# First version of a hand-synchronised five-engine Swin block: shifted-window attention, two layer norms and GELU MLP, pipelined over eight image pairs

A Trainium2 kernel in raw Bass, reviewed for correctness before it was run.

## The reference

~~~python
import numpy as np
import jax
import jax.numpy as jnp
def _softmax(x, axis=-1):
    return jax.nn.softmax(x, axis=axis)
def _gelu(x):
    return jax.nn.gelu(x, approximate=True)
def _silu(x):
    return jax.nn.silu(x)
def _sigmoid(x):
    return jax.nn.sigmoid(x)
def _layernorm(x, axis=-1, eps=1e-05):
    m = jnp.mean(x, axis=axis, keepdims=True)
    v = jnp.var(x, axis=axis, keepdims=True)
    return (x - m) / jnp.sqrt(v + eps)
def _scatter_add(tgt, idx, src, axis=0):
    return tgt.at[idx].add(src)
def _segment_sum(src, seg, n):
    return jax.ops.segment_sum(src, seg, n)
kernel_name = 'mk_conv_seq_d1_conv_nchw256_r4_8aa79f'
def setup_inputs(seed: int=0):
    np.random.seed(seed)
    _w = jnp.asarray
    def _rec_inputs():
        import jax
        import jax.numpy as jnp
        _gk = jax.random.key(seed)
        x = -0.0003929 + 0.9999 * jax.random.normal(jax.random.fold_in(_gk, 1), (16, 64, 16, 16), jnp.float32)
        return x
    x = _rec_inputs()
    def _L0_conv_setup():
        import jax, jax.numpy as jnp
        import numpy as np
        C = 64
        HEADS = 8
        WIN = 8
        SHIFT = 4
        HIDDEN = int(C * 4.0)
        EPS = 1e-06
        def _ln2d(x, g, b):
            mu = jnp.mean(x, axis=1, keepdims=True)
            var = jnp.mean(jnp.square(x - mu), axis=1, keepdims=True)
            xh = (x - mu) * jax.lax.rsqrt(var + EPS)
            return xh * g[None, :, None, None] + b[None, :, None, None]
        def _window_partition(x, win):
            b, c, h, w = x.shape
            x = x.reshape(b, c, h // win, win, w // win, win)
            x = jnp.transpose(x, (0, 2, 4, 3, 5, 1))
            return x.reshape(-1, win * win, c)
        def _window_reverse(windows, win, h, w, b):
            c = windows.shape[-1]
            x = windows.reshape(b, h // win, w // win, win, win, c)
            x = jnp.transpose(x, (0, 5, 1, 3, 2, 4))
            return x.reshape(b, c, h, w)
        def _mha(x, in_w, in_b, out_w, out_b):
            nw, L, c = x.shape
            dh = c // HEADS
            qkv = x @ in_w.T + in_b
            q, k, v = jnp.split(qkv, 3, axis=-1)
            reshape_h = lambda t: t.reshape(nw, L, HEADS, dh).transpose(0, 2, 1, 3)
            q, k, v = (reshape_h(q), reshape_h(k), reshape_h(v))
            scores = jnp.einsum('nhid,nhjd->nhij', q, k) / jnp.sqrt(jnp.float32(dh)).astype(x.dtype)
            attn = jax.nn.softmax(scores, axis=-1)
            out = jnp.einsum('nhij,nhjd->nhid', attn, v)
            out = out.transpose(0, 2, 1, 3).reshape(nw, L, c)
            return out @ out_w.T + out_b
        key = jax.random.key(seed)
        ks = jax.random.split(key, 16)
        s = lambda fan: 1.0 / np.sqrt(fan)
        return {'x': jax.random.normal(ks[0], (16, C, 16, 16), jnp.float32), 'norm1_g': jnp.ones((C,), jnp.float32), 'norm1_b': jnp.zeros((C,), jnp.float32), 'in_w': jax.random.normal(ks[1], (3 * C, C), jnp.float32) * s(C), 'in_b': jnp.zeros((3 * C,), jnp.float32), 'out_w': jax.random.normal(ks[2], (C, C), jnp.float32) * s(C), 'out_b': jnp.zeros((C,), jnp.float32), 'proj_w': jax.random.normal(ks[3], (C, C), jnp.float32) * s(C), 'proj_b': jnp.zeros((C,), jnp.float32), 'norm2_g': jnp.ones((C,), jnp.float32), 'norm2_b': jnp.zeros((C,), jnp.float32), 'fc1_w': jax.random.normal(ks[4], (HIDDEN, C), jnp.float32) * s(C), 'fc1_b': jnp.zeros((HIDDEN,), jnp.float32), 'fc2_w': jax.random.normal(ks[5], (C, HIDDEN), jnp.float32) * s(HIDDEN), 'fc2_b': jnp.zeros((C,), jnp.float32)}
    _L0_conv_all = _L0_conv_setup()
    _L0_conv_in = {k: v for k, v in _L0_conv_all.items() if k in ('norm1_g', 'norm1_b', 'in_w', 'in_b', 'out_w', 'out_b', 'proj_w', 'proj_b', 'norm2_g', 'norm2_b', 'fc1_w', 'fc1_b', 'fc2_w', 'fc2_b')}
    del _L0_conv_all
    return {'x': x, 'L0_conv_norm1_g': _L0_conv_in['norm1_g'], 'L0_conv_norm1_b': _L0_conv_in['norm1_b'], 'L0_conv_in_w': _L0_conv_in['in_w'], 'L0_conv_in_b': _L0_conv_in['in_b'], 'L0_conv_out_w': _L0_conv_in['out_w'], 'L0_conv_out_b': _L0_conv_in['out_b'], 'L0_conv_proj_w': _L0_conv_in['proj_w'], 'L0_conv_proj_b': _L0_conv_in['proj_b'], 'L0_conv_norm2_g': _L0_conv_in['norm2_g'], 'L0_conv_norm2_b': _L0_conv_in['norm2_b'], 'L0_conv_fc1_w': _L0_conv_in['fc1_w'], 'L0_conv_fc1_b': _L0_conv_in['fc1_b'], 'L0_conv_fc2_w': _L0_conv_in['fc2_w'], 'L0_conv_fc2_b': _L0_conv_in['fc2_b']}
def reference(x, L0_conv_norm1_g, L0_conv_norm1_b, L0_conv_in_w, L0_conv_in_b, L0_conv_out_w, L0_conv_out_b, L0_conv_proj_w, L0_conv_proj_b, L0_conv_norm2_g, L0_conv_norm2_b, L0_conv_fc1_w, L0_conv_fc1_b, L0_conv_fc2_w, L0_conv_fc2_b):
    import jax
    import jax.numpy as jnp
    def _L0_conv_ref(x, norm1_g, norm1_b, in_w, in_b, out_w, out_b, proj_w, proj_b, norm2_g, norm2_b, fc1_w, fc1_b, fc2_w, fc2_b):
        import jax, jax.numpy as jnp
        import numpy as np
        C = 64
        HEADS = 8
        WIN = 8
        SHIFT = 4
        HIDDEN = int(C * 4.0)
        EPS = 1e-06
        def _ln2d(x, g, b):
            mu = jnp.mean(x, axis=1, keepdims=True)
            var = jnp.mean(jnp.square(x - mu), axis=1, keepdims=True)
            xh = (x - mu) * jax.lax.rsqrt(var + EPS)
            return xh * g[None, :, None, None] + b[None, :, None, None]
        def _window_partition(x, win):
            b, c, h, w = x.shape
            x = x.reshape(b, c, h // win, win, w // win, win)
            x = jnp.transpose(x, (0, 2, 4, 3, 5, 1))
            return x.reshape(-1, win * win, c)
        def _window_reverse(windows, win, h, w, b):
            c = windows.shape[-1]
            x = windows.reshape(b, h // win, w // win, win, win, c)
            x = jnp.transpose(x, (0, 5, 1, 3, 2, 4))
            return x.reshape(b, c, h, w)
        def _mha(x, in_w, in_b, out_w, out_b):
            nw, L, c = x.shape
            dh = c // HEADS
            qkv = x @ in_w.T + in_b
            q, k, v = jnp.split(qkv, 3, axis=-1)
            reshape_h = lambda t: t.reshape(nw, L, HEADS, dh).transpose(0, 2, 1, 3)
            q, k, v = (reshape_h(q), reshape_h(k), reshape_h(v))
            scores = jnp.einsum('nhid,nhjd->nhij', q, k) / jnp.sqrt(jnp.float32(dh)).astype(x.dtype)
            attn = jax.nn.softmax(scores, axis=-1)
            out = jnp.einsum('nhij,nhjd->nhid', attn, v)
            out = out.transpose(0, 2, 1, 3).reshape(nw, L, c)
            return out @ out_w.T + out_b
        shortcut = x
        xn = _ln2d(x, norm1_g, norm1_b)
        b, c, h, w = xn.shape
        win = min(WIN, h, w)
        pad_h = (win - h % win) % win
        pad_w = (win - w % win) % win
        if pad_h or pad_w:
            xn = jnp.pad(xn, ((0, 0), (0, 0), (0, pad_h), (0, pad_w)))
        hp, wp = (xn.shape[2], xn.shape[3])
        shifted = 0 < SHIFT < win
        if shifted:
            xn = jnp.roll(xn, shift=(-SHIFT, -SHIFT), axis=(2, 3))
        windows = _window_partition(xn, win)
        attn_out = _mha(windows, in_w, in_b, out_w, out_b)
        attn_out = attn_out @ proj_w.T + proj_b
        y = _window_reverse(attn_out, win, hp, wp, b)
        if shifted:
            y = jnp.roll(y, shift=(SHIFT, SHIFT), axis=(2, 3))
        if pad_h or pad_w:
            y = y[:, :, :h, :w]
        y = shortcut + y
        z = _ln2d(y, norm2_g, norm2_b)
        z = jnp.einsum('bchw,oc->bohw', z, fc1_w) + fc1_b[None, :, None, None]
        z = jax.nn.gelu(z, approximate=False)
        z = jnp.einsum('bchw,oc->bohw', z, fc2_w) + fc2_b[None, :, None, None]
        return y + z
    def _gn(v, G=32, eps=1e-05):
        B_, C_, H_, W_ = v.shape
        g = v.reshape(B_, G, C_ // G, H_, W_)
        m = jnp.mean(g, axis=(2, 3, 4), keepdims=True)
        s = jnp.var(g, axis=(2, 3, 4), keepdims=True)
        return ((g - m) / jnp.sqrt(s + eps)).reshape(v.shape)
    def _ln_c(v, eps=1e-06):
        m = jnp.mean(v, axis=1, keepdims=True)
        s = jnp.var(v, axis=1, keepdims=True)
        return (v - m) / jnp.sqrt(s + eps)
    def _ln_t(v, eps=1e-05):
        m = jnp.mean(v, axis=-1, keepdims=True)
        s = jnp.var(v, axis=-1, keepdims=True)
        return (v - m) / jnp.sqrt(s + eps)
    def _to_tokens(v):
        B_, C_, H_, W_ = v.shape
        return v.reshape(B_, C_, H_ * W_).transpose(0, 2, 1)
    def _from_tokens(t, like):
        B_, C_, H_, W_ = like.shape
        return t.transpose(0, 2, 1).reshape(B_, C_, H_, W_)
    x = _L0_conv_ref(x, L0_conv_norm1_g, L0_conv_norm1_b, L0_conv_in_w, L0_conv_in_b, L0_conv_out_w, L0_conv_out_b, L0_conv_proj_w, L0_conv_proj_b, L0_conv_norm2_g, L0_conv_norm2_b, L0_conv_fc1_w, L0_conv_fc1_b, L0_conv_fc2_w, L0_conv_fc2_b)
    return x
_drawn_inputs = setup_inputs
def setup_inputs(seed=0):
    import zlib
    import numpy as np
    out = dict(_drawn_inputs(seed))
    spreads = {'L0_conv_norm1_g': (1.0, 0.2),
     'L0_conv_norm1_b': (0.0, 0.1),
     'L0_conv_in_b': (0.0, 0.1),
     'L0_conv_out_b': (0.0, 0.1),
     'L0_conv_proj_b': (0.0, 0.1),
     'L0_conv_norm2_g': (1.0, 0.2),
     'L0_conv_norm2_b': (0.0, 0.1),
     'L0_conv_fc1_b': (0.0, 0.1),
     'L0_conv_fc2_b': (0.0, 0.1)}
    factors = {}
    for name, (base, spread) in spreads.items():
        noise = np.random.default_rng([zlib.crc32(name.encode()), seed]).standard_normal(out[name].shape)
        drawn = base * np.exp(spread * noise) if base else spread * noise
        out[name] = jnp.asarray(drawn.astype(out[name].dtype))
    for name, factor in factors.items():
        out[name] = (out[name] * factor).astype(out[name].dtype)
    return out
~~~

## The kernel

A first version; none has passed the check yet.

The kernel runs the whole block on one core in fp32. Two images sit side by side on the partitions, eight tiles are software-pipelined across all engines, and every dependency is an explicit semaphore. Norm gains and biases, and the product of the two output projections, are folded into the weights on chip. Block-diagonal queries and head-masked keys give all eight heads' scores in one matmul. The MLP runs at the end in four 512-column steps, with double-buffered results stored as each step finishes.

~~~python
from contextlib import ExitStack
import numpy as np
import concourse.bass as bass
from concourse import mybir
F32 = mybir.dt.float32
ALU = mybir.AluOpType
ACT = mybir.ActivationFunctionType
AX = mybir.AxisListType
B, C, HH, WW = 16, 64, 16, 16
WIN, SHIFT = 8, 4
HEADS = 8
D = C // HEADS
HIDDEN = 4 * C
EPS = 1e-6
P = 128
TOK = HH * WW
TILES = B // 2
L = WIN * WIN
PAIRS = TOK // L
BLK = TOK // P
GRP = BLK * 2
M2 = HIDDEN // P
STEP = 2 * TOK
STEPS = TILES // 2
ALL = TILES * TOK
NV = 12
G1, B1, BQ, OUTB, PROJB, G2, B2, FC2B, FC1B = 0, 1, 2, 5, 6, 7, 8, 9, 10
NM = 12
EARLY = P + NM + NV + 3 * C
LATE = P + HIDDEN + M2 * C + 2 * P
def swin_block_kernel(nc, x_tok_d, x_ch_d, early_d, late_d, out_d):
    ctx = ExitStack()
    with ctx:
        def sb(name, shape):
            return ctx.enter_context(nc.sbuf_tensor(name, shape, F32))
        def bank(name):
            return ctx.enter_context(nc.psum_tensor(name, [P, 512], F32))
        def sem(name):
            return ctx.enter_context(nc.semaphore(name))
        x_tok = sb("x_tok", [P, ALL])
        x_ch = sb("x_ch", [P, ALL])
        early = sb("early", [P, EARLY])
        late = sb("late", [P, LATE])
        ident = early[:, 0:P]
        half_mask = early[:, P:P + 2]
        head_mask = early[:, P + 2:P + 2 + HEADS]
        row_mask = early[:, P + 10:P + 12]
        vec = early[:, P + NM:P + NM + NV]
        w_in_t = early[:, P + NM + NV:EARLY]
        perm_v = late[:, 0:P]
        w_fc1_t = late[:, P:P + HIDDEN]
        w_fc2_t = late[:, P + HIDDEN:P + HIDDEN + M2 * C]
        out_w_x = late[0:C, LATE - 2 * P:LATE - P]
        proj_w_t = late[0:C, LATE - P:LATE]
        w_qkv = sb("w_qkv", [P, 3, P])
        b_qkv = sb("b_qkv", [P, 4])
        w_out = sb("w_out", [P, 2, C])
        b_out = sb("b_out", [P, 1])
        w_fc1 = sb("w_fc1", [P, 2, HIDDEN])
        b_fc1 = sb("b_fc1", [P, M2])
        stats1 = sb("stats1", [P, 2, GRP, 6])
        mv1 = sb("mv1", [P, 2, GRP, 2])
        var1 = sb("var1", [P, 2, GRP])
        rstd1 = sb("rstd1", [P, 2, GRP])
        stats2 = sb("stats2", [P, 2, GRP, 6])
        mv2 = sb("mv2", [P, 2, GRP, 2])
        var2 = sb("var2", [P, 2, GRP])
        rstd2 = sb("rstd2", [P, 2, GRP])
        minus_half = sb("minus_half", [P, GRP])
        xhat = sb("xhat", [P, 2, TOK])
        zhat = sb("zhat", [P, 2, TOK])
        xn = sb("xn", [P, 2, TOK])
        q_bd = sb("q_bd", [P, 2, PAIRS, P])
        k_ch = sb("k_ch", [P, 2, TOK])
        k_mask = sb("k_mask", [P, 2, PAIRS, HEADS, L])
        v_ch = sb("v_ch", [P, PAIRS, 2, L])
        v_z = sb("v_z", [P, 2, PAIRS, P])
        row_max = sb("row_max", [P, 2, HEADS])
        shifted = sb("shifted", [P, 2, 512])
        probs = sb("probs", [P, 2, 512])
        probs_t = sb("probs_t", [P, 2, 512])
        row_sum = sb("row_sum", [P, 2, PAIRS, HEADS])
        recip = sb("recip", [P, PAIRS * HEADS])
        recip_x = sb("recip_x", [P, PAIRS * HEADS, 2 * D])
        recip_t = sb("recip_t", [P, 512])
        attn = sb("attn", [P, PAIRS, 2, L])
        y_tile = sb("y_tile", [P, 2, TOK])
        y_all = sb("y_all", [P, ALL])
        z_all = sb("z_all", [P, ALL])
        hidden = sb("hidden", [P, 2, 4, STEP])
        result = sb("result", [P, 2, STEP])
        ps_s = [bank("ps_s0"), bank("ps_s1")]
        ps_pt = bank("ps_pt")
        ps_u = [bank("ps_u0"), bank("ps_u1")]
        ps_m0, ps_m1, ps_m2 = bank("ps_m0"), bank("ps_m1"), bank("ps_m2")
        ps_h = [ps_s[0], ps_s[1], ps_pt, ps_m0]
        ps_f = ps_u
        s_early, s_late = sem("s_early"), sem("s_late")
        s_xtok, s_xch = [sem(f"s_xtok{i}") for i in range(4)], sem("s_xch")
        s_zero, s_wqkv, s_bps, s_bias, s_lps, s_latew = (
            sem("s_zero"), sem("s_wqkv"), sem("s_bps"), sem("s_bias"), sem("s_lps"), sem("s_latew"))
        s_st1, s_mv1, s_var1, s_rstd1, s_xhat, s_x1, s_xn = (
            sem("s_st1"), sem("s_mv1"), sem("s_var1"), sem("s_rstd1"), sem("s_xhat"), sem("s_x1"), sem("s_xn"))
        s_qk, s_qkch, s_kmask, s_v, s_vch, s_vt, s_vz = (
            sem("s_qk"), sem("s_qkch"), sem("s_kmask"), sem("s_v"), sem("s_vch"), sem("s_vt"), sem("s_vz"))
        s_scores, s_max, s_shift, s_exp, s_sum, s_pt, s_ptsb, s_pv = (
            sem("s_scores"), sem("s_max"), sem("s_shift"), sem("s_exp"), sem("s_sum"), sem("s_pt"),
            sem("s_ptsb"), sem("s_pv"))
        s_recip, s_recx, s_r, s_rsb, s_attn, s_proj, s_y, s_ycopy, s_yt = (
            sem("s_recip"), sem("s_recx"), sem("s_r"), sem("s_rsb"), sem("s_attn"), sem("s_proj"),
            sem("s_y"), sem("s_ycopy"), sem("s_yt"))
        s_st2, s_mv2, s_var2, s_rstd2, s_zhat, s_zt, s_z = (
            sem("s_st2"), sem("s_mv2"), sem("s_var2"), sem("s_rstd2"), sem("s_zhat"), sem("s_zt"), sem("s_z"))
        s_fc1, s_gelu, s_fc2, s_res, s_out = (
            sem("s_fc1"), sem("s_gelu"), sem("s_fc2"), sem("s_res"), sem("s_out"))
        XTOK = [(0, 1), (1, 2), (2, 4), (4, 8)]
        def xtok_load(k):
            return next(i for i, (a, b) in enumerate(XTOK) if a <= k < b)
        def tile_ok(k):
            return 0 <= k < TILES
        block = ctx.enter_context(nc.Block())
        @block.sync
        def _(sp):
            a, b = XTOK[0]
            sp.dma_start(x_tok[:, a * TOK:b * TOK], x_tok_d[:, a * TOK:b * TOK]).then_inc(s_xtok[0], 16)
            for i in range(1, 4):
                a, b = XTOK[i]
                sp.dma_start(x_tok[:, a * TOK:b * TOK], x_tok_d[:, a * TOK:b * TOK]).then_inc(s_xtok[i], 16)
            sp.dma_start(late[:], late_d).then_inc(s_late, 16)
            sp.dma_start(x_ch[:], x_ch_d).then_inc(s_xch, 16)
            for s in range(STEPS):
                sp.wait_ge(s_res, s + 1)
                sp.dma_start(out_d[:, s * STEP:(s + 1) * STEP], result[:, s % 2, :]).then_inc(s_out, 16)
            sp.wait_ge(s_out, 16 * STEPS)
        @block.tensor
        def _(pe):
            def scores(g):
                k, p = g // PAIRS, g % PAIRS
                if p == 0:
                    pe.wait_ge(s_kmask, k + 1)
                    pe.wait_ge(s_qkch, 3 * k + 3)
                if g >= 2:
                    pe.wait_ge(s_shift, g - 1)
                nc.tensor.matmul(ps_s[g % 2][:], q_bd[:, k % 2, p, :],
                                 k_mask[:, k % 2, p].rearrange("q h j -> q (h j)"),
                                 start=True, stop=True).then_inc(s_scores, 1)
            def transpose_probs(g):
                pe.wait_ge(s_exp, g + 1)
                if g >= 1:
                    pe.wait_ge(s_ptsb, g)
                for hp in range(4):
                    ins = nc.tensor.transpose(ps_pt[:, hp * P:(hp + 1) * P],
                                              probs[:, g % 2, hp * P:(hp + 1) * P], ident)
                ins.then_inc(s_pt, 1)
            def weigh_values(g):
                k, p = g // PAIRS, g % PAIRS
                pe.wait_ge(s_ptsb, g + 1)
                if p == 0:
                    pe.wait_ge(s_vz, 2 * k + 2)
                    if k >= 2:
                        pe.wait_ge(s_attn, k - 1)
                for hp in range(4):
                    ins = nc.tensor.matmul(ps_u[k % 2][32 * hp:32 * hp + 32, p * P:(p + 1) * P],
                                           v_z[:, k % 2, p, 32 * hp:32 * hp + 32],
                                           probs_t[:, g % 2, hp * P:(hp + 1) * P],
                                           start=True, stop=True, tile_position=(0, 32 * hp))
                ins.then_inc(s_pv, 1)
            def x_transpose(k):
                pe.wait_ge(s_xhat, k + 1)
                if k >= 1:
                    pe.wait_ge(s_vz, 2 * k)
                for b in range(BLK):
                    ins = nc.tensor.transpose(ps_m0[:, b * P:(b + 1) * P],
                                              xhat[:, k % 2, b * P:(b + 1) * P], ident)
                ins.then_inc(s_x1, 1)
            def project_qk(k):
                pe.wait_ge(s_xn, k + 1)
                for i in range(2):
                    ins = nc.tensor.matmul(ps_m0[:, i * TOK:(i + 1) * TOK], w_qkv[:, i, :], xn[:, k % 2, :],
                                           start=True, stop=True)
                ins.then_inc(s_qk, 1)
            def project_v(k):
                pe.wait_ge(s_qkch, 3 * k + 3)
                nc.tensor.matmul(ps_m0[:, 0:TOK], w_qkv[:, 2, :], xn[:, k % 2, :],
                                 start=True, stop=True).then_inc(s_v, 1)
            def v_transpose(k):
                pe.wait_ge(s_vch, k + 1)
                if k == 0:
                    pe.wait_ge(s_late, 16)
                for p in range(PAIRS):
                    ins = nc.tensor.transpose(ps_m0[:, p * P:(p + 1) * P],
                                              v_ch[:, p].rearrange("q u j -> q (u j)"), perm_v)
                ins.then_inc(s_vt, 1)
            def recip_transpose(k):
                pe.wait_ge(s_recx, k + 1)
                if k >= 2:
                    pe.wait_ge(s_z, k - 1)
                for p in range(PAIRS):
                    ins = nc.tensor.transpose(
                        ps_m1[:, p * P:(p + 1) * P],
                        recip_x[:, p * HEADS:(p + 1) * HEADS, :].rearrange("q h e -> q (h e)"), ident)
                ins.then_inc(s_r, 1)
            def project_out(k):
                pe.wait_ge(s_attn, k + 1)
                if k == 0:
                    pe.wait_ge(s_latew, 4)
                if k >= 1:
                    pe.wait_ge(s_zhat, k)
                for w in range(2):
                    ins = nc.tensor.matmul(ps_m2[C * w:C * w + C, 0:TOK], w_out[:, w, :], attn[:, :, w, :],
                                           start=True, stop=True)
                ins.then_inc(s_proj, 1)
            def y_transpose(k):
                pe.wait_ge(s_y, k + 1)
                for b in range(BLK):
                    ins = nc.tensor.transpose(ps_m2[:, b * P:(b + 1) * P],
                                              y_tile[:, k % 2, b * P:(b + 1) * P], ident)
                ins.then_inc(s_yt, 1)
            def z_transpose(k):
                pe.wait_ge(s_zhat, k + 1)
                pe.wait_ge(s_rsb, min(k + 2, TILES))
                for b in range(BLK):
                    ins = nc.tensor.transpose(ps_m1[:, b * P:(b + 1) * P],
                                              zhat[:, k % 2, b * P:(b + 1) * P], ident)
                ins.then_inc(s_zt, 1)
            def fc1(s):
                pe.wait_ge(s_z, 2 * s + 2)
                for n in range(4):
                    w, m = n // M2, n % M2
                    if s >= 1:
                        pe.wait_ge(s_gelu, 4 * (s - 1) + n + 1)
                    nc.tensor.matmul(ps_h[n][:], w_fc1[:, w, m * P:(m + 1) * P],
                                     z_all[:, s * STEP:(s + 1) * STEP], start=True, stop=True).then_inc(s_fc1, 1)
            def fc2(s):
                if s >= 2:
                    pe.wait_ge(s_res, s - 1)
                for m in range(M2):
                    for w in range(2):
                        n = w * M2 + m
                        pe.wait_ge(s_gelu, 4 * s + n + 1)
                        ins = nc.tensor.matmul(ps_f[s % 2][C * w:C * w + C, :], w_fc2_t[:, m * C:(m + 1) * C],
                                               hidden[:, s % 2, n, :], start=(m == 0), stop=(m == M2 - 1))
                ins.then_inc(s_fc2, 1)
            pe.wait_ge(s_early, 16)
            for i in range(3):
                for w in range(2):
                    ins = nc.tensor.matmul(ps_u[1][C * w:C * w + C, i:i + 1], w_in_t[0:C, i * C:(i + 1) * C],
                                           vec[0:C, B1:B1 + 1], start=True, stop=True)
            ins.then_inc(s_bps, 1)
            x_transpose(0)
            pe.wait_ge(s_wqkv, 2)
            for t in range(-1, TILES):
                for p in range(PAIRS):
                    g = PAIRS * t + p
                    late_slot = (p == 3)
                    if g + 1 >= 0 and g + 1 < TILES * PAIRS and t >= 0:
                        scores(g + 1)
                    if p == 0 and tile_ok(t + 1):
                        project_qk(t + 1)
                    if p == 1:
                        if tile_ok(t - 1):
                            recip_transpose(t - 1)
                    if p == 2 and tile_ok(t - 2):
                        z_transpose(t - 2)
                    if t >= 0:
                        transpose_probs(g)
                        if g >= 1:
                            weigh_values(g - 1)
                    if p == 1 and tile_ok(t + 1):
                        project_v(t + 1)
                    if p == 2:
                        if tile_ok(t + 1):
                            v_transpose(t + 1)
                        if tile_ok(t - 1):
                            project_out(t - 1)
                    if p == 3:
                        if tile_ok(t + 2):
                            x_transpose(t + 2)
                        if tile_ok(t - 1):
                            y_transpose(t - 1)
                    if t == -1 and p == 3:
                        pe.wait_ge(s_late, 16)
                        pe.wait_ge(s_bias, 2)
                        nc.tensor.matmul(ps_u[1][:, 0:C], out_w_x, proj_w_t[:, 0:C], start=True, stop=True)
                        nc.tensor.matmul(ps_u[1][:, C:C + 1], proj_w_t, vec[0:C, OUTB:OUTB + 1],
                                         start=True, stop=True)
                        for m in range(M2):
                            ins = nc.tensor.matmul(ps_u[1][:, C + 1 + m:C + 2 + m],
                                                   w_fc1_t[0:C, m * P:(m + 1) * P],
                                                   vec[0:C, B2:B2 + 1], start=True, stop=True)
                        ins.then_inc(s_lps, 1)
                        scores(0)
            weigh_values(TILES * PAIRS - 1)
            fc1(0)
            recip_transpose(TILES - 1)
            z_transpose(TILES - 2)
            fc2(0)
            project_out(TILES - 1)
            fc1(1)
            y_transpose(TILES - 1)
            fc2(1)
            fc1(2)
            z_transpose(TILES - 1)
            fc2(2)
            fc1(3)
            fc2(3)
        @block.vector
        def _(dve):
            def stats(k, src, stats_b, mv_b, s_st, s_mv):
                for n in range(GRP):
                    ins = nc.vector.bn_stats(stats_b[:, k % 2, n, :], src[:, n * C:(n + 1) * C])
                ins.then_inc(s_st, 1)
                dve.wait_ge(s_st, k + 1)
                for n in range(GRP):
                    ins = nc.vector.bn_aggr(mv_b[:, k % 2, n, :], stats_b[:, k % 2, n, :])
                ins.then_inc(s_mv, 1)
            def normalise(k, dst, src, mv_b, rstd_b, s_done):
                for n in range(GRP):
                    ins = nc.vector.tensor_scalar(dst[:, k % 2, n * C:(n + 1) * C], src[:, n * C:(n + 1) * C],
                                                  mv_b[:, k % 2, n, 0:1], rstd_b[:, k % 2, n:n + 1],
                                                  op0=ALU.subtract, op1=ALU.mult)
                ins.then_inc(s_done, 1)
            def ln1_stats(k):
                dve.wait_ge(s_xtok[xtok_load(k)], 16)
                if k >= 2:
                    dve.wait_ge(s_var1, k - 1)
                stats(k, x_tok[:, k * TOK:(k + 1) * TOK], stats1, mv1, s_st1, s_mv1)
            def ln1_apply(k):
                dve.wait_ge(s_rstd1, k + 1)
                if k >= 2:
                    dve.wait_ge(s_x1, k - 1)
                normalise(k, xhat, x_tok[:, k * TOK:(k + 1) * TOK], mv1, rstd1, s_xhat)
            def ln2_stats(k):
                dve.wait_ge(s_yt, k + 1)
                stats(k, ps_m2[:, 0:TOK], stats2, mv2, s_st2, s_mv2)
            def ln2_apply(k):
                dve.wait_ge(s_rstd2, k + 1)
                if k >= 2:
                    dve.wait_ge(s_zt, k - 1)
                normalise(k, zhat, ps_m2[:, 0:TOK], mv2, rstd2, s_zhat)
            def softmax_shift(g):
                s3 = ps_s[g % 2][:].rearrange("q (h j) -> q h j", h=HEADS)
                dve.wait_ge(s_scores, g + 1)
                nc.vector.tensor_reduce(row_max[:, g % 2, :], s3, axis=AX.X, op=ALU.max).then_inc(s_max, 1)
                dve.wait_ge(s_max, g + 1)
                if g >= 2:
                    dve.wait_ge(s_exp, g - 1)
                nc.vector.tensor_tensor(shifted[:, g % 2, :].rearrange("q (h j) -> q h j", h=HEADS), s3,
                                        row_max[:, g % 2, :].unsqueeze(2).to_broadcast([P, HEADS, L]),
                                        op=ALU.subtract).then_inc(s_shift, 1)
            def softmax_sum(g):
                k, p = g // PAIRS, g % PAIRS
                dve.wait_ge(s_exp, g + 1)
                nc.vector.tensor_reduce(row_sum[:, k % 2, p, :],
                                        probs[:, g % 2, :].rearrange("q (h j) -> q h j", h=HEADS),
                                        axis=AX.X, op=ALU.add).then_inc(s_sum, 1)
            def reciprocal(k):
                dve.wait_ge(s_sum, PAIRS * (k + 1))
                if k >= 1:
                    dve.wait_ge(s_recx, k)
                nc.vector.reciprocal(recip[:], row_sum[:, k % 2].rearrange("q p h -> q (p h)")).then_inc(s_recip, 1)
            def normalise_attn(k):
                dve.wait_ge(s_pv, PAIRS * (k + 1))
                dve.wait_ge(s_rsb, k + 1)
                if k >= 1:
                    dve.wait_ge(s_proj, k)
                nc.vector.tensor_tensor(attn[:].rearrange("q p w i -> q (p w i)"), ps_u[k % 2][:], recip_t[:],
                                        op=ALU.mult).then_inc(s_attn, 1)
            def residual(k):
                dve.wait_ge(s_proj, k + 1)
                if k == 0:
                    dve.wait_ge(s_xch, 16)
                if k >= 2:
                    dve.wait_ge(s_yt, k - 1)
                    dve.wait_ge(s_ycopy, k - 1)
                nc.vector.scalar_tensor_tensor(y_tile[:, k % 2, :], ps_m2[:, 0:TOK], b_out[:, 0:1],
                                               x_ch[:, k * TOK:(k + 1) * TOK],
                                               op0=ALU.add, op1=ALU.add).then_inc(s_y, 1)
            def finish(s):
                dve.wait_ge(s_fc2, s + 1)
                if s >= 2:
                    dve.wait_ge(s_out, 16 * (s - 1))
                nc.vector.scalar_tensor_tensor(result[:, s % 2, :], ps_f[s % 2][:], vec[:, FC2B:FC2B + 1],
                                               y_all[:, s * STEP:(s + 1) * STEP],
                                               op0=ALU.add, op1=ALU.add).then_inc(s_res, 1)
            ln1_stats(0)
            dve.wait_ge(s_early, 16)
            for w in range(2):
                nc.vector.tensor_scalar(w_qkv[:, :, w * C:(w + 1) * C],
                                        w_in_t.rearrange("q (s e) -> q s e", s=3),
                                        vec[:, G1:G1 + 1], half_mask[:, w:w + 1],
                                        op0=ALU.mult, op1=ALU.mult).then_inc(s_wqkv, 1)
            ln1_apply(0)
            dve.wait_ge(s_bps, 1)
            nc.vector.tensor_tensor(b_qkv[:, 0:3], ps_u[1][:, 0:3], vec[:, BQ:BQ + 3], op=ALU.add).then_inc(s_bias, 1)
            dve.wait_ge(s_bias, 1)
            nc.vector.tensor_scalar(b_qkv[:, 3:4], b_qkv[:, 0:1], float(D) ** -0.5, None,
                                    op0=ALU.mult).then_inc(s_bias, 1)
            ln1_stats(1)
            ln1_apply(1)
            dve.wait_ge(s_late, 16)
            for w in range(2):
                nc.vector.tensor_scalar(w_fc1[:, w, :], w_fc1_t, vec[:, G2:G2 + 1], half_mask[:, w:w + 1],
                                        op0=ALU.mult, op1=ALU.mult).then_inc(s_latew, 1)
            dve.wait_ge(s_lps, 1)
            for w in range(2):
                nc.vector.tensor_scalar(w_out[:, w, :], ps_u[1][:, 0:C], row_mask[:, w:w + 1], None,
                                        op0=ALU.mult).then_inc(s_latew, 1)
            nc.vector.tensor_tensor(b_out[:], ps_u[1][:, C:C + 1], vec[:, PROJB:PROJB + 1],
                                    op=ALU.add).then_inc(s_latew, 1)
            nc.vector.tensor_tensor(b_fc1[:], ps_u[1][:, C + 1:C + 1 + M2], vec[:, FC1B:FC1B + M2],
                                    op=ALU.add).then_inc(s_latew, 1)
            softmax_shift(0)
            for t in range(TILES):
                for p in range(PAIRS):
                    g = PAIRS * t + p
                    if g + 1 < TILES * PAIRS:
                        softmax_shift(g + 1)
                    softmax_sum(g)
                    if p == 0:
                        if tile_ok(t - 1):
                            ln2_stats_k = t - 2
                        if tile_ok(t - 2):
                            ln2_stats(t - 2)
                    if p == 1:
                        if tile_ok(t - 2):
                            ln2_apply(t - 2)
                        if tile_ok(t - 1):
                            normalise_attn(t - 1)
                    if p == 2:
                        if tile_ok(t + 2):
                            ln1_stats(t + 2)
                            ln1_apply(t + 2)
                        if tile_ok(t - 1):
                            residual(t - 1)
                    if p == 3:
                        reciprocal(t)
            ln2_stats(TILES - 2)
            normalise_attn(TILES - 1)
            ln2_apply(TILES - 2)
            residual(TILES - 1)
            finish(0)
            ln2_stats(TILES - 1)
            ln2_apply(TILES - 1)
            for s in range(1, STEPS):
                finish(s)
        @block.scalar
        def _(act):
            def evacuate_xn(k):
                act.wait_ge(s_x1, k + 1)
                nc.scalar.activation(xn[:, k % 2, :], ps_m0[:, 0:TOK], ACT.Copy).then_inc(s_xn, 1)
            def evacuate_qk(k):
                act.wait_ge(s_qk, k + 1)
                for w in range(2):
                    r = slice(C * w, C * w + C)
                    nc.scalar.activation(q_bd[r, k % 2, :, w * L:(w + 1) * L],
                                         ps_m0[r, 0:TOK].rearrange("q (p i) -> q p i", p=PAIRS),
                                         ACT.Identity, bias=b_qkv[r, 3:4], scale=float(D) ** -0.5).then_inc(s_qkch, 1)
                nc.scalar.activation(k_ch[:, k % 2, :], ps_m0[:, TOK:2 * TOK], ACT.Identity,
                                     bias=b_qkv[:, 1:2]).then_inc(s_qkch, 1)
            def evacuate_v(k):
                act.wait_ge(s_v, k + 1)
                nc.scalar.activation(v_ch[:], ps_m0[:, 0:TOK].rearrange("q (p i) -> q p i", p=PAIRS)
                                     .unsqueeze(2).to_broadcast([P, PAIRS, 2, L]),
                                     ACT.Identity, bias=b_qkv[:, 2:3]).then_inc(s_vch, 1)
            def evacuate_vt(k):
                act.wait_ge(s_vt, k + 1)
                for u in range(2):
                    r = slice(L * u, L * u + L)
                    c = slice(2 * D * u, 2 * D * u + 2 * D)
                    nc.scalar.activation(
                        v_z[r, k % 2].rearrange("q p (a e) -> q (p a) e", e=4 * D)[:, :, c],
                        ps_m0[r, :].rearrange("q (b e) -> q b e", e=4 * D)[:, :, c],
                        ACT.Copy).then_inc(s_vz, 1)
            def exponentiate(g):
                act.wait_ge(s_shift, g + 1)
                if g >= 2:
                    act.wait_ge(s_pt, g - 1)
                    act.wait_ge(s_sum, g - 1)
                nc.scalar.activation(probs[:, g % 2, :], shifted[:, g % 2, :], ACT.Exp).then_inc(s_exp, 1)
            def evacuate_pt(g):
                act.wait_ge(s_pt, g + 1)
                if g >= 2:
                    act.wait_ge(s_pv, g - 1)
                nc.scalar.activation(probs_t[:, g % 2, :], ps_pt[:], ACT.Copy).then_inc(s_ptsb, 1)
            def evacuate_r(k):
                act.wait_ge(s_r, k + 1)
                if k >= 1:
                    act.wait_ge(s_attn, k)
                nc.scalar.activation(recip_t[:], ps_m1[:], ACT.Copy).then_inc(s_rsb, 1)
            def evacuate_z(k):
                act.wait_ge(s_zt, k + 1)
                nc.scalar.activation(z_all[:, k * TOK:(k + 1) * TOK], ps_m1[:, 0:TOK], ACT.Copy).then_inc(s_z, 1)
            def gelu(s):
                for n in range(4):
                    act.wait_ge(s_fc1, 4 * s + n + 1)
                    if s >= 2:
                        act.wait_ge(s_fc2, s - 1)
                    nc.scalar.activation(hidden[:, s % 2, n, :], ps_h[n][:], ACT.Gelu,
                                         bias=b_fc1[:, n % M2:n % M2 + 1]).then_inc(s_gelu, 1)
            act.dma_start(early[:], early_d).then_inc(s_early, 16)
            evacuate_xn(0)
            act.wait_ge(s_bias, 2)
            act.wait_ge(s_zero, 3)
            evacuate_qk(0)
            evacuate_v(0)
            evacuate_vt(0)
            evacuate_xn(1)
            exponentiate(0)
            for t in range(TILES):
                for p in range(PAIRS):
                    g = PAIRS * t + p
                    if g + 1 < TILES * PAIRS:
                        exponentiate(g + 1)
                    evacuate_pt(g)
                    if p == 0 and tile_ok(t + 1):
                        evacuate_qk(t + 1)
                    if p == 1:
                        if tile_ok(t - 1):
                            evacuate_r(t - 1)
                        if tile_ok(t + 1):
                            evacuate_v(t + 1)
                    if p == 2:
                        if tile_ok(t - 2):
                            evacuate_z(t - 2)
                        if tile_ok(t + 1):
                            evacuate_vt(t + 1)
                    if p == 3 and tile_ok(t + 2):
                        evacuate_xn(t + 2)
            act.wait_ge(s_latew, 6)
            evacuate_r(TILES - 1)
            gelu(0)
            evacuate_z(TILES - 2)
            gelu(1)
            gelu(2)
            evacuate_z(TILES - 1)
            gelu(3)
        @block.gpsimd
        def _(pool):
            def rstd(k, mv_b, var_b, rstd_b, s_mv, s_var, s_rstd):
                pool.wait_ge(s_mv, k + 1)
                nc.gpsimd.tensor_scalar(var_b[:, k % 2, :], mv_b[:, k % 2, :, 1], 1.0, EPS,
                                        op0=ALU.mult, op1=ALU.add).then_inc(s_var, 1)
                pool.wait_ge(s_var, k + 1)
                nc.gpsimd.tensor_tensor(rstd_b[:, k % 2, :], var_b[:, k % 2, :], minus_half[:],
                                        op=ALU.pow).then_inc(s_rstd, 1)
            def mask_k(k):
                pool.wait_ge(s_qkch, 3 * k + 3)
                if k == 0:
                    pool.wait_ge(s_early, 16)
                for h in range(HEADS):
                    ins = nc.gpsimd.tensor_scalar(k_mask[:, k % 2, :, h, :],
                                                  k_ch[:, k % 2, :].rearrange("q (p j) -> q p j", p=PAIRS),
                                                  head_mask[:, h:h + 1], 0.0, op0=ALU.mult, op1=ALU.add)
                ins.then_inc(s_kmask, 1)
            def expand_recip(k):
                pool.wait_ge(s_recip, k + 1)
                if k >= 1:
                    pool.wait_ge(s_r, k)
                nc.gpsimd.tensor_scalar(recip_x[:], recip[:].unsqueeze(2).to_broadcast([P, PAIRS * HEADS, 2 * D]),
                                        1.0, 0.0, op0=ALU.mult, op1=ALU.add).then_inc(s_recx, 1)
            def copy_y(k):
                pool.wait_ge(s_y, k + 1)
                nc.gpsimd.tensor_scalar(y_all[:, k * TOK:(k + 1) * TOK], y_tile[:, k % 2, :], 1.0, 0.0,
                                        op0=ALU.mult, op1=ALU.add).then_inc(s_ycopy, 1)
            nc.gpsimd.memset(minus_half[:], -0.5).then_inc(s_zero, 1)
            nc.gpsimd.memset(q_bd[:], 0.0).then_inc(s_zero, 1)
            nc.gpsimd.memset(v_z[:], 0.0).then_inc(s_zero, 1)
            pool.wait_ge(s_zero, 1)
            rstd(0, mv1, var1, rstd1, s_mv1, s_var1, s_rstd1)
            rstd(1, mv1, var1, rstd1, s_mv1, s_var1, s_rstd1)
            mask_k(0)
            for t in range(TILES + 1):
                if tile_ok(t - 1):
                    expand_recip(t - 1)
                if tile_ok(t - 2):
                    rstd(t - 2, mv2, var2, rstd2, s_mv2, s_var2, s_rstd2)
                if tile_ok(t + 1):
                    mask_k(t + 1)
                if tile_ok(t + 2):
                    rstd(t + 2, mv1, var1, rstd1, s_mv1, s_var1, s_rstd1)
                if tile_ok(t - 1):
                    copy_y(t - 1)
            rstd(TILES - 1, mv2, var2, rstd2, s_mv2, s_var2, s_rstd2)
def kernel(**inputs):
    import concourse.bacc as bacc
    from concourse.bass_utils import run_bass_kernel_spmd
    a = {k.replace("L0_conv_", ""): np.asarray(v) for k, v in inputs.items()}
    f = a["x"].dtype
    xr = np.roll(a["x"], (-SHIFT, -SHIFT), (2, 3)).reshape(2, TILES, C, HH // WIN, WIN, WW // WIN, WIN)
    x_ch = xr.transpose(0, 2, 1, 3, 5, 4, 6).reshape(P, ALL)
    x_tok = xr.transpose(5, 4, 6, 1, 3, 0, 2).reshape(P, ALL)
    q = np.arange(P)
    ident = np.eye(P, dtype=f)
    masks = np.zeros((P, NM), f)
    masks[q, q // C] = 1
    masks[q, 2 + q % C // D] = 1
    masks[q, 10 + q // D % 2] = 1
    perm = ident.reshape(P, 2, HEADS, D).transpose(0, 2, 1, 3).reshape(P, P)
    def twice(v):
        return np.concatenate([v, v], 0)
    in_b = a["in_b"].reshape(3, C)
    vecs = np.stack([twice(a["norm1_g"]), twice(a["norm1_b"]), twice(in_b[0]), twice(in_b[1]), twice(in_b[2]),
                     twice(a["out_b"]), twice(a["proj_b"]), twice(a["norm2_g"]), twice(a["norm2_b"]),
                     twice(a["fc2_b"]), a["fc1_b"][:P], a["fc1_b"][P:]], 1)
    early = np.concatenate([ident, masks, vecs, twice(a["in_w"].T)], 1)
    out_w_x = a["out_w"].reshape(C, HEADS, 1, D).repeat(2, 2).reshape(C, P)
    proj_w_t = np.concatenate([a["proj_w"].T, a["proj_w"].T], 1)
    late = np.concatenate([perm, twice(a["fc1_w"].T),
                           a["fc2_w"].T.reshape(M2, P, C).transpose(1, 0, 2).reshape(P, M2 * C),
                           twice(out_w_x), twice(proj_w_t)], 1)
    nc = bacc.Bacc("TRN2", target_bir_lowering=False, num_devices=1)
    arrays, args = {}, []
    for name, v in (("x_tok_d", x_tok), ("x_ch_d", x_ch), ("early_d", early), ("late_d", late)):
        arrays[name] = np.ascontiguousarray(v)
        args.append(nc.dram_tensor(name, v.shape, mybir.dt.from_np(v.dtype), kind="ExternalInput").ap())
    args.append(nc.dram_tensor("out_d", (P, ALL), F32, kind="ExternalOutput").ap())
    swin_block_kernel(nc, *args)
    r = run_bass_kernel_spmd(nc, [arrays], core_ids=[0])
    out = np.asarray(r.results[0]["out_d"]).reshape(2, C, TILES, HH // WIN, WW // WIN, WIN, WIN)
    out = out.transpose(0, 2, 1, 3, 5, 4, 6).reshape(B, C, HH, WW)
    return np.roll(out, (SHIFT, SHIFT), (2, 3))
~~~

## The check

The check is the build for the chip, then a run in the instruction-level simulator with its race detector on. The run must end, and the outputs must be finite and agree with the reference within bounds. The ways it can end:

A. it passes
B. a data race: two accesses to the same memory (SBUF, PSUM or DRAM) that nothing orders, a PSUM bank conflict among them
C. a semaphore race: a wait that different increments can meet, or an increment or clear that is not ordered with a wait and can change what the wait sees
D. deadlock or hang: instructions wait on each other for ever, whether the build finds the cycle, the simulator stops, or the run times out
E. NaN or inf turns up in an output or on the way
F. wrong values: finite, but they differ from the reference by more than the check allows
G. a read of memory that was never written or still holds another tile's data, or an access out of bounds
H. the build refuses the kernel: no space, an operand or instruction that the hardware rules do not allow, or a check of the builder such as low-precision accumulation
I. the chip stops the program with an error

## The review, before the run

**Layout and values.** `x_ch` is (w,c) by (tile, pair, i). `x_tok` blocks transpose into that same order. `perm_v` maps V to (h,w,d) columns. `v_z` keeps only the head half matching its key rows, so `weigh_values` yields (h,w',d) rows, and `row_mask` in `w_out` picks w'=w. `recip_x` repeats each reciprocal 16 times, which matches those rows. The query bias is scaled once, in `b_qkv[:, 3:4]`. The values agree with the reference.

**Uninitialised reads.** `q_bd` and `v_z` are zeroed before ACT writes them (`act.wait_ge(s_zero, 3)`). Every PSUM range that is read is fully written first. Safe.

**Space.** Eight full banks and roughly 115 KiB of SBUF per partition fit.

**ps_m0.** The chain is x_transpose, s_xn, project_qk, s_qkch 3k+3, project_v, s_vch, v_transpose, then s_vz 2k before the next x_transpose. Strictly serial.

**ps_m1.** `recip_transpose(1)` has no direct wait for `evacuate_r(0)`. `normalise_attn(0)` waits on s_rsb before `reciprocal(1)`, which orders it. `z_transpose(7)` follows `evacuate_z(6)` through s_gelu 8 in `fc2(1)`. Safe.

**ps_m2.** `project_out(k)` waits s_zhat ≥ k, after both DVE reads of the previous tile. Safe.

**ps_u.** Setup reads of `ps_u[1]` precede `softmax_shift(0)` on DVE, and `scores(2)` waits on s_shift. Later reuse waits on s_attn; in the tail, on s_attn and s_res. Safe.

**ps_s, ps_pt, probs, probs_t, shifted.** All two-deep reuse waits name trip g-2, and `ps_pt` names g-1. In the tail, `ps_h` reuse is covered by s_exp 32, s_ptsb 32 and s_vz 16.

**y_all.** `finish(3)` needs `copy_y(7)`. That copy precedes `rstd(7)` on Pool, and `ln2_apply(7)` waits s_rstd2 8. Safe through in-order Pool completion.

**Deadlock.** The prologue, trips t=0 to 7 and the tail all close. One long tail chain is expand_recip(7), recip_transpose(7), evacuate_r(7), normalise_attn(7), ln2_apply(6), z_transpose(6), evacuate_z(6), gelu(1). Nothing in it waits on its own successor.

**Semaphores with one engine as producer.** s_qkch, s_vz, s_latew, s_bias, s_gelu and s_zero each rise in one engine's order. Safe.

**Loads.** Each input DMA has its own semaphore, including four for `x_tok` on the same SP queue. Safe.

**Stores: least trusted.** All four output DMAs raise one semaphore: `result[:, s % 2, :]).then_inc(s_out, 16)`. SP waits only on s_res before issuing each, never on the previous store. So store 0 and store 1 may both be in flight.

`finish(2)` overwrites `result[:, 0]` after `dve.wait_ge(s_out, 16 * (s - 1))`, which is s_out ≥ 16. That is meant to say "store 0 has finished reading". Store 1 also adds 16, and `finish(1)` precedes `finish(2)` on DVE, so store 1 can already be issued. The value 16 can come from store 1, or from part of each.

`finish(3)` waits for 32 with stores 0, 1 and 2 possibly pending, so it has the same ambiguity. No other path orders store 0 before `finish(2)`.

The Trainium skill's DMA page ("DMA: Bandwidth & Descriptors") says completion is not FIFO per issuing engine and asks for one semaphore per in-flight slot. Real timing probably lets store 0 finish first, since a full MLP step separates the stores, but nothing enforces it. Only the last wait, for 64, is unambiguous. A detector that treats DMAs on one queue as ordered would accept this.

**Build risks.** These are `pow` in a Pool `tensor_tensor`, a permutation passed as the transpose's identity, a 3-D moving operand `attn[:, :, w, :]` against a 2-D output, and inferred tile positions at partition 64. Each looks legal, but no line in the kernel proves it.

Chances: A 28%, B 9%, C 46%, D 2%, E 1%, F 4%, G 2%, H 7%, I 1%.

Forecast: C.

## The result

The version failed with a semaphore race.

~~~text
SemaphoreRace: DVE (I-1424) waits for semaphore $155 s_out >= 16, which can be met by SP (I-59) (incremented it to 16) and also by SP (I-61) (incremented it to 32): on hardware the wait may pass after either.
~~~

## The repair

A later version passed the same check. Against the failing version:

~~~diff
--- before.py
+++ after.py
@@ -111,8 +111,8 @@
             sem("s_y"), sem("s_ycopy"), sem("s_yt"))
         s_st2, s_mv2, s_var2, s_rstd2, s_zhat, s_zt, s_z = (
             sem("s_st2"), sem("s_mv2"), sem("s_var2"), sem("s_rstd2"), sem("s_zhat"), sem("s_zt"), sem("s_z"))
-        s_fc1, s_gelu, s_fc2, s_res, s_out = (
-            sem("s_fc1"), sem("s_gelu"), sem("s_fc2"), sem("s_res"), sem("s_out"))
+        s_fc1, s_gelu, s_fc2, s_res = sem("s_fc1"), sem("s_gelu"), sem("s_fc2"), sem("s_res")
+        s_out = [sem(f"s_out{s}") for s in range(STEPS)]
         XTOK = [(0, 1), (1, 2), (2, 4), (4, 8)]
         def xtok_load(k):
             return next(i for i, (a, b) in enumerate(XTOK) if a <= k < b)
@@ -130,8 +130,9 @@
             sp.dma_start(x_ch[:], x_ch_d).then_inc(s_xch, 16)
             for s in range(STEPS):
                 sp.wait_ge(s_res, s + 1)
-                sp.dma_start(out_d[:, s * STEP:(s + 1) * STEP], result[:, s % 2, :]).then_inc(s_out, 16)
-            sp.wait_ge(s_out, 16 * STEPS)
+                sp.dma_start(out_d[:, s * STEP:(s + 1) * STEP], result[:, s % 2, :]).then_inc(s_out[s], 16)
+            for s in range(STEPS):
+                sp.wait_ge(s_out[s], 16)
         @block.tensor
         def _(pe):
             def scores(g):
@@ -252,7 +253,6 @@
             for t in range(-1, TILES):
                 for p in range(PAIRS):
                     g = PAIRS * t + p
-                    late_slot = (p == 3)
                     if g + 1 >= 0 and g + 1 < TILES * PAIRS and t >= 0:
                         scores(g + 1)
                     if p == 0 and tile_ok(t + 1):
@@ -379,7 +379,7 @@
             def finish(s):
                 dve.wait_ge(s_fc2, s + 1)
                 if s >= 2:
-                    dve.wait_ge(s_out, 16 * (s - 1))
+                    dve.wait_ge(s_out[s - 2], 16)
                 nc.vector.scalar_tensor_tensor(result[:, s % 2, :], ps_f[s % 2][:], vec[:, FC2B:FC2B + 1],
                                                y_all[:, s * STEP:(s + 1) * STEP],
                                                op0=ALU.add, op1=ALU.add).then_inc(s_res, 1)
@@ -418,8 +418,6 @@
                         softmax_shift(g + 1)
                     softmax_sum(g)
                     if p == 0:
-                        if tile_ok(t - 1):
-                            ln2_stats_k = t - 2
                         if tile_ok(t - 2):
                             ln2_stats(t - 2)
                     if p == 1:
~~~

## Which parts matter

Each of these was run through the same check:

- only the part of the repair at lines 255 to 255 (from `late_slot = (p == 3)`) of the failing version: failed with a semaphore race, as before
- only the part of the repair at lines 421 to 422 (from `if tile_ok(t - 1):`) of the failing version: failed with a semaphore race, as before
- the repair without its part at lines 255 to 255 (from `late_slot = (p == 3)`) of the failing version: passed the check
- the repair without its part at lines 421 to 422 (from `if tile_ok(t - 1):`) of the failing version: passed the check

## Why

**The fault.** The four output stores all raise one semaphore. SP runs `sp.wait_ge(s_res, s + 1)` and then issues `result[:, s % 2, :]).then_inc(s_out, 16)`. It does not wait for one store before issuing the next. DVE guards the reuse of `result` with a running total on that semaphore: `dve.wait_ge(s_out, 16 * (s - 1))`.

**The arithmetic.** That wait exists only for `s >= 2`. It asks for 16 at s = 2 and for 32 at s = 3. The message names a DVE wait for `s_out >= 16`, so the waiter is `finish(2)`, about to overwrite `result[:, 0, :]`, the buffer that store 0 reads.

SP I-59, which brought the semaphore to 16, is store 0. SP I-61, which brought it to 32, is store 1.

**The order of events.**
- `finish(0)` raises `s_res` to 1, and SP issues store 0.
- `finish(1)` has no wait on `s_out`. It raises `s_res` to 2, and SP issues store 1, whether or not store 0 has finished.
- DVE reaches `finish(2)` with both stores possibly pending. Both add to the counter it waits on, so a reading of 16 does not identify store 0.

Nothing else orders store 0 before `finish(2)`. Its remaining guard, `s_fc2`, covers the matmul output and not the store. The message shows that the checker does not take two DMAs issued by SP as finishing in issue order.

The wait for 32 in `finish(3)` has the same weakness, with store 2 able to add to the count. The message names only the wait for 16, so this second case is reasoning and not run. The last wait, `sp.wait_ge(s_out, 16 * STEPS)`, needs all four stores in full and was never ambiguous.

**What the repair does.** `s_out` becomes a list with one semaphore per store. Store s raises `s_out[s]` once, by 16, and `finish(s)` waits with `dve.wait_ge(s_out[s - 2], 16)`. Only store 0 can now satisfy the wait in `finish(2)`, and only store 1 the one in `finish(3)`. The closing loop `sp.wait_ge(s_out[s], 16)` keeps the end of the program waiting for every store.

This is a cure and not a silencing. The wait now means that the store which read this half of `result` is complete, and the two-deep buffering is unchanged.

**What has nothing to do with it.** The repair also deletes `late_slot = (p == 3)` and the pair of lines that set `ln2_stats_k`. Both are plain Python assignments whose names are never used. Each deletion alone failed as before, and the repair passed with either one of them left out. The `s_out` edits were not split by any run. They belong together, because once `s_out` is a list every use of it has to index it.

**What is not settled.** Two semaphores, `s_out[s % 2]`, with the counts adjusted should also be enough. Store 2 cannot be issued before `finish(2)` has passed its wait on store 0, so each semaphore would have at most one store in flight (not run). The evidence also does not show whether the failing version would have produced wrong numbers in any run.

## On a chip

It can do harm on a chip: the Trainium skill's DMA page says each participating DMA engine adds its own +1 and that two in-flight DMAs sharing a semaphore can fill a count before the earlier one has landed, with stale data observed on trn2. Here fast engines counted twice could bring `s_out` to 16 while a slow engine still reads its share of store 0, so `finish(2)` would overwrite `result[:, 0, :]` and step 2 values would go out in step 0's columns. How likely the timing makes this is not shown.

## The review in hindsight

The review named the fault and chose its letter. The deciding step was to ask which increments can reach the guard's value: SP "never" waits "on the previous store", `finish(1)` precedes `finish(2)` on DVE, so store 1 can already be adding to `s_out`. It then checked that "no other path orders store 0 before `finish(2)`", which closed the escape.

One detail is loose as a claim about the chip: "The value 16 can come from store 1, or from part of each." Both stores span 128 partitions, so by the DMA page both use all 16 engines, and an engine's increment lands only after that engine's earlier writes. Store 1's full count would therefore imply that store 0 had landed. The dangerous case is the mixture.

The caveat that "a detector that treats DMAs on one queue as ordered would accept this" was fair, and the message answers it. The listed build risks did not materialise: the repaired version keeps those lines and passed.

## What to carry to other kernels

For every wait on a DMA semaphore, list all the transfers that may have been issued by then and that raise it. If the awaited total can be reached without the full count of the one transfer that matters, the wait does not show that this transfer is complete, even when a single engine issues them all. With double-buffered stores, give each in-flight slot or each store its own semaphore. Where a counter is shared, check whether the wait asks for everything that can have been issued by then, as this kernel's last wait on SP did.
